# A change to a kernel

A Trainium2 kernel in Tile. Each change is traced through the code before it is run; then its result is given, and at the end why.

## The inputs

From the reference program:

~~~python
kernel_name = 'mk_hybrid_d1_jaxref_r4_fc7ed8'
~~~

The reference program's inputs, by name, type and shape:

~~~text
L0_attn_a_query: float32 [2, 1024, 512]
L0_attn_a_Wq: float32 [512, 512]
L0_attn_a_Wk: float32 [512, 512]
L0_attn_a_Wv: float32 [512, 512]
L0_attn_a_Wout: float32 [512, 512]
L0_attn_a_lambda_q1: float32 [16]
L0_attn_a_lambda_k1: float32 [16]
L0_attn_a_lambda_q2: float32 [16]
L0_attn_a_lambda_k2: float32 [16]
L0_attn_a_rms_weight: float32 [32]
L0_attn_b_ln_w: float32 [512]
L0_attn_b_ln_b: float32 [512]
L0_attn_b_W_in: float32 [512, 1536]
L0_attn_b_b_in: float32 [1536]
L0_attn_b_W_out: float32 [512, 512]
L0_attn_b_b_out: float32 [512]
L0_ffn_router_w: float32 [8, 512]
L0_ffn_down_w: float32 [8, 16, 512]
L0_ffn_up_w: float32 [8, 512, 16]
~~~

## The kernel

This version passes the check below.

~~~python
import math
from contextlib import ExitStack
import numpy as np
import concourse.bass as bass
import concourse.tile as tile
from concourse import mybir
from concourse.masks import make_identity
from concourse._compat import with_exitstack
F32 = mybir.dt.float32
AF = mybir.ActivationFunctionType
ALU = mybir.AluOpType
AX = mybir.AxisListType
PSUM = bass.MemoryType.PSUM
P = 128
NB, T, E = 2, 1024, 512
NT = NB * T
JT = T // P
NTILE = NT // P
EC = E // P
NH, HD = 16, 16
NQ = 4
NE, NI = 8, 16
LAMBDA_INIT = 0.8 - 0.6 * math.exp(-0.3 * 12)
EPS = 1e-5
NEG = -1e30
def constants():
    f = np.float32
    t = np.arange(T, dtype=f)
    def tiled(a):
        return np.ascontiguousarray(a.reshape(JT, P, -1).transpose(1, 0, 2).reshape(P, -1))
    inv = (f(1.0) / np.power(f(10000.0), np.arange(0, HD, 2, dtype=f) / f(HD))).astype(f)
    fr = np.outer(t, inv).astype(f)
    rope_a = np.concatenate([tiled(np.cos(fr)), tiled(np.sin(fr)), tiled(-np.sin(fr))], axis=1).astype(f)
    rot = E // 2
    inv = (f(1.0) / np.power(f(10000.0), np.arange(0, rot, 2, dtype=f) / f(rot))).astype(f)
    fr = (t[:, None] * inv[None, :]).astype(f)
    rope_b = np.concatenate([tiled(np.cos(fr)), tiled(np.sin(fr))], axis=1).astype(f)
    x = np.linspace(0.0, 1.0, T // 2 + 1)
    taps = np.fft.irfft(np.exp(-0.5 * (x / 0.15) ** 2), n=T)
    lag = (128 * np.arange(JT)[None, :, None] + np.arange(P)[None, None, :] - np.arange(P)[:, None, None]) % T
    filt_k = taps[lag].reshape(P, JT * P).astype(f)
    tri = np.tile(np.tril(np.ones((NE, NE), f), -1).reshape(1, -1), (P, 1))
    return {"c_rope_a": rope_a, "c_rope_b": rope_b, "c_filt": filt_k, "c_tri": tri}
@with_exitstack
def hybrid_layer_kernel(ctx: ExitStack, tc: tile.TileContext, i: dict, out: bass.AP):
    nc = tc.nc
    with tc.high_priority():
        nc.scalar.preload_act_table_set("natural_log_exp_and_others")
    const = ctx.enter_context(tc.tile_pool(name="const", bufs=1))
    stat = ctx.enter_context(tc.tile_pool(name="stat", bufs=4))
    x_dram = i["query"].rearrange("b (j p) e -> p (b j) e", p=P)
    out_v = out.rearrange("b (j p) e -> p (b j) e", p=P)
    ident = const.tile([P, P], F32, tag="ident", name="ident")
    make_identity(nc, ident)
    def rsqrt(v, n, key):
        r0 = stat.tile([P, n], F32, tag=f"r0_{n}", name=f"r0_{key}")
        nc.scalar.activation(r0, v, AF.Ln)
        nc.scalar.activation(r0, r0, AF.Exp, scale=-0.5)
        t = stat.tile([P, n], F32, tag=f"rt_{n}", name=f"rt_{key}")
        nc.vector.scalar_tensor_tensor(t, v, -0.5, r0, ALU.mult, ALU.mult)
        nc.vector.tensor_mul(t, t, r0)
        r = stat.tile([P, n], F32, tag=f"rr_{n}", name=f"rr_{key}")
        nc.vector.scalar_tensor_tensor(r, t, 1.5, r0, ALU.add, ALU.mult)
        return r
    def norm_stats(srcs, key):
        n = len(srcs)
        mv = stat.tile([P, n, 2], F32, tag=f"mv_{n}", name=f"mv_{key}")
        for k, s in enumerate(srcs):
            st = stat.tile([P, 6], F32, tag="bnst", name=f"bn_{key}_{k}")
            nc.vector.bn_stats(st, s)
            nc.vector.bn_aggr(mv[:, k, :], st)
        v = stat.tile([P, n], F32, tag=f"var_{n}", name=f"var_{key}")
        nc.vector.tensor_scalar_add(v, mv[:, :, 1], EPS)
        return mv, rsqrt(v, n, key)
    def normalize(dst, src, mv, rstd, k):
        nc.vector.tensor_scalar(
            dst, src, mv[:, k, 0:1], rstd[:, k : k + 1], ALU.subtract, ALU.mult
        )
    PLACE = [4, 5, 6, 7, 3, 2, 1, 0]
    late = ctx.enter_context(ExitStack())
    with ExitStack() as sa:
        keep = sa.enter_context(tc.tile_pool(name="keep", bufs=1))
        a_sb = [keep.tile([P, JT, E], F32, tag=f"a{b}", name=f"a_{b}") for b in range(NB)]
        wrms = keep.tile([P, 1], F32, tag="wrms", name="wrms")
        neg_lam = keep.tile([P, 1], F32, tag="neg_lam", name="neg_lam")
        with ExitStack() as sp:
            early = ExitStack()
            wa = early.enter_context(tc.tile_pool(name="wa", bufs=1, side="right"))
            proj = early.enter_context(tc.tile_pool(name="proj", bufs=2, side="right"))
            big = sp.enter_context(tc.tile_pool(name="big", bufs=1))
            tally = sp.enter_context(tc.tile_pool(name="tally", bufs=2))
            work = sp.enter_context(tc.tile_pool(name="work", bufs=2))
            ps_s = sp.enter_context(tc.tile_pool(name="ps_s", bufs=3, space=PSUM))
            ps_m = sp.enter_context(tc.tile_pool(name="ps_m", bufs=2, space=PSUM))
            def misc(name):
                return ps_m.tile([P, 512], F32, tag="misc", name=name)
            def spare(name):
                return ps_s.tile([P, 2, 512], F32, tag="s", name=name)[:, 0, :]
            xin = {}
            def load_x(n):
                xin[n] = proj.tile([P, E], F32, tag="xin", name=f"xin_{n}", bufs=4)
                nc.sync.dma_start(xin[n], x_dram[:, n, :])
            for n in range(4):
                load_x(n)
            rope_a = wa.tile([P, 3, JT, HD // 2], F32, tag="rope_a", name="rope_a_sb")
            nc.sync.dma_start(rope_a, i["c_rope_a"].rearrange("p (s j f) -> p s j f", s=3, j=JT))
            wqkv = wa.tile([P, EC, NQ, 384], F32, tag="wqkv", name="wqkv")
            for qt in range(NQ):
                for w, name in enumerate(("Wq", "Wk", "Wv")):
                    nc.sync.dma_start(
                        wqkv[:, :, qt, w * P : (w + 1) * P],
                        i[name][:, qt * P : (qt + 1) * P].rearrange("(c p) f -> p c f", p=P),
                    )
                if qt == 0:
                    for n in range(4, JT):
                        load_x(n)
            for k in range(4):
                nc.sync.dma_start(wrms[32 * k : 32 * k + 32, :], i["rms_weight"].rearrange("(p o) -> p o", o=1))
            lam_in = wa.tile([P, 4, HD], F32, tag="lam_in", name="lam_in")
            for k, name in enumerate(("lambda_q1", "lambda_q2", "lambda_k1", "lambda_k2")):
                nc.sync.dma_start(lam_in[:, k, :], i[name].partition_broadcast(P))
            wdr = const.tile([P, EC, P + NE], F32, tag="wdr", name="wdr_sb")
            nc.sync.dma_start(wdr, i["w_dr"].rearrange("(c p) f -> p c f", p=P))
            wup = const.tile([P, E], F32, tag="wup", name="wup_sb")
            nc.sync.dma_start(wup, i["w_up"])
            tri = const.tile([P, NE, NE], F32, tag="tri", name="tri_sb")
            nc.sync.dma_start(tri, i["c_tri"].rearrange("p (e f) -> p e f", e=NE))
            mask = big.tile([P, T], F32, tag="mask", name="mask")
            nc.gpsimd.memset(mask, 0.0)
            nc.gpsimd.affine_select(
                out=mask[:, T - P : T],
                in_=mask[:, T - P : T],
                compare_op=ALU.is_ge,
                fill=NEG,
                base=0,
                pattern=[[-1, P]],
                channel_multiplier=1,
            )
            qkpads = []
            for k in range(2):
                qp = wa.tile([P, 16, 32], F32, tag=f"qkpad{k}", name=f"qkpad{k}")
                nc.gpsimd.memset(qp, 0.0)
                qkpads.append(qp)
            vals = [big.tile([P, JT, P], F32, tag=f"v{k}", name=f"v{k}") for k in range(3)]
            lp = wa.tile([P, 2, HD], F32, tag="lp", name="lp")
            nc.vector.tensor_mul(lp, lam_in[:, 0:2, :], lam_in[:, 2:4, :])
            ls = wa.tile([P, 2], F32, tag="ls", name="ls")
            nc.vector.tensor_reduce(ls, lp, AX.X, ALU.add)
            nc.scalar.activation(ls, ls, AF.Exp)
            nc.vector.scalar_tensor_tensor(
                neg_lam, ls[:, 1:2], LAMBDA_INIT, ls[:, 0:1], ALU.subtract, ALU.subtract
            )
            nc.vector.tensor_scalar_mul(wrms, wrms, 1.0 - LAMBDA_INIT)
            xnT = {}
            def norm(b, g):
                xs = [xin[b * JT + 2 * g + k] for k in range(2)]
                mv, rstd = norm_stats(xs, f"a{b}_{g}")
                for k in range(2):
                    normalize(xs[k], xs[k], mv, rstd, k)
            def spread(b, j, bank):
                if j == 0:
                    xnT[b] = wa.tile([P, EC, T], F32, tag="xnT", name=f"xnT_{b}")
                xt = xin[b * JT + j]
                tp = bank(f"xnTp_{b}_{j}")
                for c in range(EC):
                    nc.tensor.transpose(tp[:, c * P : (c + 1) * P], xt[:, c * P : (c + 1) * P], ident)
                nc.scalar.copy(xnT[b][:, :, j * P : (j + 1) * P], tp.rearrange("p (c q) -> p c q", c=EC))
            qkT = {}
            COS, SIN, NSIN = range(3)
            def project(b, qt, j, bank, lo=0, hi=384):
                pp = bank(f"qkv_{b}_{qt}_{j}_{lo}")
                for c in range(EC):
                    nc.tensor.matmul(
                        pp[:, lo:hi],
                        xnT[b][:, c, j * P : (j + 1) * P],
                        wqkv[:, c, qt, lo:hi],
                        start=(c == 0),
                        stop=(c == EC - 1),
                    )
                if hi == 384:
                    nc.scalar.copy(vals[(b * NQ + qt) % 3][:, j, :], pp[:, 256:384])
                if lo == 256:
                    return
                key = f"{b}_{qt}_{j}"
                raw = proj.tile([P, 16, HD // 2, 2], F32, tag="raw", name=f"raw_{key}")
                nc.scalar.copy(raw, pp[:, 0:256].rearrange("p (g f s) -> p g f s", g=16, s=2))
                cos = rope_a[:, COS, j, None, :, None].to_broadcast([P, 16, HD // 2, 2])
                sin = rope_a[:, SIN, j, None, :].to_broadcast([P, 16, HD // 2])
                nsin = rope_a[:, NSIN, j, None, :].to_broadcast([P, 16, HD // 2])
                rb = proj.tile([P, 16, HD // 2, 2], F32, tag="rb", name=f"rb_{key}")
                nc.gpsimd.tensor_mul(rb[:, :, :, 0], raw[:, :, :, 1], nsin)
                nc.gpsimd.tensor_mul(rb[:, :, :, 1], raw[:, :, :, 0], sin)
                nc.gpsimd.tensor_mul(raw, raw, cos)
                nc.gpsimd.tensor_add(
                    qkpads[j % 2][:, :, 0:HD],
                    raw.rearrange("p g f s -> p g (f s)"),
                    rb.rearrange("p g f s -> p g (f s)"),
                )
            def turn(b, qt, j, bank):
                if j == 0:
                    qkT[b, qt] = big.tile([P, 2, 2, T], F32, tag="qkT", name=f"qkT_{b}_{qt}", bufs=2)
                tp = bank(f"qkTp_{b}_{qt}_{j}")
                qp = qkpads[j % 2]
                for c in range(4):
                    nc.tensor.transpose(
                        tp[:, c * P : (c + 1) * P],
                        qp[:, 4 * c : 4 * c + 4, :].rearrange("p g f -> p (g f)"),
                        ident,
                    )
                nc.scalar.copy(
                    qkT[b, qt][:, :, :, j * P : (j + 1) * P], tp.rearrange("p (s k q) -> p s k q", s=2, k=2)
                )
            PHASES = []
            for h in range(2):
                for e in range(4):
                    PHASES.append([(h, 7 - e, 5 * h + e, 0)] + ([(h, e - 1, 5 * h + e, 1)] if e else []))
            PHASES.insert(4, [(0, 3, 4, 1), (1, 3, 9, 1)])
            NP = len(PHASES)
            units = [(b, qt, blk) for b in range(NB) for qt in range(NQ) for blk in range(2)]
            NU = len(units)
            least, sums = {}, {}
            weights, turned = {}, {}
            held = {}
            def scores(n, ph):
                b, qt, blk = units[n]
                t = qkT[b, qt]
                rows = PHASES[ph]
                if ph == 0:
                    least[n] = tally.tile([P, 10, 2, 2], F32, tag="least", name=f"least_{n}")
                    sums[n] = [
                        tally.tile([P, 10, 2], F32, tag=f"sums{mm}", name=f"sums{mm}_{n}")
                        for mm in range(2)
                    ]
                    nc.gpsimd.memset(sums[n][0], 1.0)
                key = f"{n}_{ph}"
                s = [ps_s.tile([P, T], F32, tag="s", name=f"s{mm}_{key}") for mm in range(2)]
                ps = [
                    work.tile([P, T], F32, tag=f"p{mm}", name=f"p{mm}_{key}", bufs=(4, 2)[mm])
                    for mm in range(2)
                ]
                pieces, spans, at = [], [], 0
                for h, j, e, side in rows:
                    w = P * (j + 1)
                    spans.append((at, w, e, side))
                    for s0 in range(0, w, 512):
                        pieces.append((h, j, at + s0, s0, min(512, w - s0)))
                    at += w
                assert at == T
                for h, j, c0, s0, w in pieces:
                    for mm in range(2):
                        r0 = 64 * h + 32 * mm
                        nc.tensor.matmul(
                            s[mm][:, c0 : c0 + w],
                            t[r0 : r0 + HD, 0, blk, j * P : (j + 1) * P],
                            t[r0 : r0 + HD, 1, blk, s0 : s0 + w],
                            start=True,
                            stop=True,
                        )
                held[n, ph] = s, ps, spans
            def exponentials(n, ph):
                s, ps, spans = held[n, ph]
                for mm in range(2):
                    for c0, w, e, side in spans:
                        low = least[n][:, e, side, mm : mm + 1]
                        sv = s[mm][:, c0 : c0 + w]
                        nc.vector.tensor_tensor_reduce(
                            sv, sv, mask[:, T - w : T], -(HD**-0.5), 3.0e38, ALU.add, ALU.min, low
                        )
                    for c0, w, e, side in spans:
                        low = least[n][:, e, side, mm : mm + 1]
                        sv = s[mm][:, c0 : c0 + w]
                        nc.scalar.activation(
                            ps[mm][:, c0 : c0 + w],
                            sv,
                            AF.Exp,
                            bias=low,
                            scale=-1.0,
                            accum_out=sums[n][mm][:, e, side : side + 1],
                        )
            def join(n, ph):
                _, ps, spans = held.pop((n, ph))
                key = f"{n}_{ph}"
                (e0, i0), (e1, i1) = spans[0][2:], spans[-1][2:]
                if len(spans) == 1:
                    pick = (slice(None), slice(e0, e0 + 1), i0)
                elif e0 == e1:
                    pick = (slice(None), e0, slice(0, 2))
                else:
                    pick = (slice(None), slice(e0, e1 + 1, e1 - e0), 1)
                ratio = tally.tile([P, 2], F32, tag="ratio", name=f"ratio_{key}", bufs=4)
                rv = ratio[:, 0 : len(spans)]
                nc.vector.reciprocal(rv, sums[n][1][pick])
                nc.vector.scalar_tensor_tensor(rv, sums[n][0][pick], neg_lam, rv, ALU.mult, ALU.mult)
                for k, (c0, w, e, side) in enumerate(spans):
                    nc.vector.scalar_tensor_tensor(
                        ps[0][:, c0 : c0 + w],
                        ps[1][:, c0 : c0 + w],
                        ratio[:, k : k + 1],
                        ps[0][:, c0 : c0 + w],
                        ALU.mult,
                        ALU.add,
                    )
                weights[n, ph] = ps[0]
            def transpose(n, ph, half):
                if half == 0:
                    dt = work.tile([P, JT, P], F32, tag="dt", name=f"dt_{n}_{ph}", bufs=7)
                    k = 0
                    for h, j, _, _ in PHASES[ph]:
                        for kk in range(j + 1):
                            turned[n, h, j, kk] = (dt, k)
                            k += 1
                    weights[n, ph] = (weights[n, ph], dt)
                d, dt = weights[n, ph]
                tp = misc(f"dtp_{n}_{ph}_{half}")
                for k in range(4):
                    c0 = 512 * half + k * P
                    nc.tensor.transpose(tp[:, k * P : (k + 1) * P], d[:, c0 : c0 + P], ident)
                nc.scalar.copy(dt[:, 4 * half : 4 * half + 4, :], tp.rearrange("p (k q) -> p k q", k=4))
            def weigh(n, h):
                b, qt, blk = units[n]
                po = misc(f"po_{n}_{h}")
                col = 32 * (2 * blk + h)
                order = [[(7 - g, k) for k in range(8 - g)] + [(g, k) for k in range(g + 1)] for g in range(4)]
                for step in range(JT + 1):
                    for g in range(4):
                        j, k = order[g][step]
                        dt, at = turned[n, h, j, k]
                        c0 = 0 if j >= 4 else P
                        nc.tensor.matmul(
                            po[32 * g : 32 * g + 32, c0 : c0 + P],
                            vals[(b * NQ + qt) % 3][:, k, col : col + 32],
                            dt[:, at, :],
                            start=(k == 0),
                            stop=(k == j),
                            tile_position=(0, 32 * g),
                        )
                oT = work.tile([P, 2 * P], F32, tag="oT", name=f"oT_{n}_{h}")
                nc.scalar.copy(oT, po[:, 0 : 2 * P])
                turned[n, h] = oT
            def finish(n, h):
                key = f"{n}_{h}"
                oT = turned[n, h]
                tp = misc(f"oTp_{key}")
                for k in range(2):
                    nc.tensor.transpose(tp[:, k * P : (k + 1) * P], oT[:, k * P : (k + 1) * P], ident)
                turned[n, h] = tp
            def place(n, h):
                b, qt, blk = units[n]
                key = f"{n}_{h}"
                tp = turned[n, h]
                rec = tally.tile([P, 5, 2], F32, tag="rec", name=f"rec_{key}")
                nc.vector.reciprocal(rec, sums[n][0][:, 5 * h : 5 * h + 5, :])
                col = 32 * (4 * qt + 2 * blk + h)
                for side in range(2):
                    nc.vector.tensor_mul(
                        a_sb[b][:, 4 * side : 4 * side + 4, col : col + 32],
                        tp[:, side * P : (side + 1) * P].rearrange("p (g f) -> p g f", g=4),
                        rec[:, side : side + 4, side, None].to_broadcast([P, 4, 32]),
                    )
            small, large = {}, {}
            def at(which, t, what, *args):
                which.setdefault(t, []).append((what, args))
            def do(which, t):
                for what, args in which.pop(t, ()):
                    what(*args)
            for n in range(NU):
                t = n * NP
                nxt = n // 2 + 1
                if nxt < NB * NQ:
                    b, qt = divmod(nxt, NQ)
                    for k, (t_in, t_turn, t_v) in enumerate(((0, 3, 3), (1, 4, 4), (4, 6, 6), (5, 8, 8))):
                        j = 4 * (n % 2) + k
                        if qt == 0:
                            if j % 2 == 0:
                                for q in range(2):
                                    at(large, t + t_in - 12 + q, load_x, b * JT + j + q)
                                at(large, t + t_in - 4, norm, b, j // 2)
                            at(small, t + t_in - 1, spread, b, j, misc)
                        at(large, t + t_in, project, b, qt, j, misc, 0, 256)
                        at(large, t + t_v, project, b, qt, j, misc, 256, 384)
                        at(small, t + t_turn, turn, b, qt, j, misc)
                for h, (t_sum, t_end) in enumerate(((7, 8), (NP + 2, NP + 3))):
                    at(large, t + t_sum, weigh, n, h)
                    at(small, t + t_end, finish, n, h)
                    at(large, t + t_end, place, n, h)
            ordered = {mybir.EngineType.PE, mybir.EngineType.DVE, mybir.EngineType.Activation}
            with tc.manual_schedule(engines=ordered):
                for j in range(JT):
                    if j % 2 == 0:
                        norm(0, j // 2)
                    spread(0, j, spare)
                for j in range(JT + 1):
                    if j < JT:
                        project(0, 0, j, spare)
                    if j >= 1:
                        turn(0, 0, j - 1, spare)
                for t in range(NU * NP + 4):
                    now, last, old = (divmod(t - k, NP) if 0 <= t - k < NU * NP else None for k in range(3))
                    if now:
                        scores(*now)
                    if old:
                        transpose(*old, 0)
                        transpose(*old, 1)
                    do(small, t)
                    if now:
                        exponentials(*now)
                    if last:
                        join(*last)
                    do(large, t)
                    if t == (NU - 2) * NP:
                        early.close()
                        xpool = late.enter_context(
                            tc.tile_pool(name="xpool", bufs=1, side="right", reuse_waits="tile")
                        )
                        x_sb = xpool.tile([P, NTILE, E], F32, tag="x", name="x_sb")
                        for g in range(4):
                            nc.sync.dma_start(x_sb[:, 4 * g : 4 * g + 4, :], x_dram[:, 4 * g : 4 * g + 4, :])
                        mixw = sa.enter_context(
                            tc.tile_pool(name="mixw", bufs=1, side="right", reuse_waits="tile")
                        )
                        filt = mixw.tile([P, JT, P], F32, tag="filt", name="filt_sb")
                        nc.sync.dma_start(filt, i["c_filt"].rearrange("p (d q) -> p d q", d=JT))
                        wout = mixw.tile([P, EC, E], F32, tag="wout", name="wout_sb")
                        nc.sync.dma_start(wout, i["Wout"].rearrange("(c p) f -> p c f", p=P))
                        for c in range(EC):
                            nc.gpsimd.tensor_scalar_mul(wout[:, c, :], wout[:, c, :], wrms)
                assert not small and not large
        with ExitStack() as sb:
            wb = sb.enter_context(tc.tile_pool(name="wb", bufs=1, reuse_waits="tile"))
            work = sb.enter_context(tc.tile_pool(name="workb", bufs=2, reuse_waits="tile"))
            ps_w = sb.enter_context(tc.tile_pool(name="ps_w", bufs=6, space=PSUM))
            ps_t = sb.enter_context(tc.tile_pool(name="ps_t", bufs=2, space=PSUM))
            def load_b(name, src, shape):
                t = wb.tile(shape, F32, tag=name, name=f"{name}_sb")
                nc.sync.dma_start(t, src)
                return t
            win = wb.tile([P, EC, 3 * E], F32, tag="win", name="win_sb")
            for c in range(EC):
                nc.sync.dma_start(win[:, c, :], i["W_in"][c * P : (c + 1) * P, :])
            lnw = load_b("lnw", i["ln_w"].rearrange("(c p) -> p c", p=P), [P, EC])
            lnb = load_b("lnb", i["ln_b"].rearrange("(c p) -> p c", p=P), [P, EC])
            rope_b = load_b(
                "rope_b", i["c_rope_b"].rearrange("p (s j f) -> p s j f", s=2, j=JT), [P, 2, JT, E // 4]
            )
            wob = load_b("wob", i["W_out"].rearrange("(c p) f -> p c f", p=P), [P, EC, E])
            bias = wb.tile([P, 3 * E], F32, tag="bias", name="bias_sb")
            nc.sync.dma_start(bias, i["b_in"].partition_broadcast(P))
            bout = wb.tile([P, E], F32, tag="bout", name="bout_sb")
            nc.sync.dma_start(bout, i["b_out"].partition_broadcast(P))
            one = wb.tile([P, 1], F32, tag="one", name="one")
            nc.gpsimd.memset(one, 1.0)
            def wide(name):
                return ps_w.tile([P, 512], F32, tag="wide", name=name)
            def w2k(name, tag, bufs=2):
                return work.tile([P, E], F32, tag=tag, name=name, bufs=bufs)
            def transposed(dst, src, key):
                tp = ps_t.tile([P, 512], F32, tag="tp", name=f"tp_{key}")
                for c in range(EC):
                    nc.tensor.transpose(tp[:, c * P : (c + 1) * P], src[:, c * P : (c + 1) * P], ident)
                nc.scalar.copy(dst, tp.rearrange("p (c q) -> p c q", c=EC))
            def moments(n, key):
                st = stat.tile([P, 6], F32, tag="bnst", name=f"bn_{key}")
                nc.vector.bn_stats(st, x_sb[:, n, :])
                mv = stat.tile([P, 2], F32, tag="mv", name=f"mv_{key}")
                nc.vector.bn_aggr(mv, st)
                return mv
            ys, yns, yTs = {}, {}, {}
            def filtered(n):
                b, j = divmod(n, JT)
                y = wide(f"y_{n}")
                for k in range(JT):
                    nc.tensor.matmul(
                        y, filt[:, (j - k) % JT, :], a_sb[b][:, PLACE[k], :], start=(k == 0), stop=(k == JT - 1)
                    )
                sq = w2k(f"sq_{n}", "sq", bufs=1)
                nc.scalar.activation(sq, y, AF.Square)
                ms = stat.tile([P, NH], F32, tag="ms", name=f"ms_{n}")
                nc.vector.tensor_reduce(ms, sq.rearrange("p (h f) -> p h f", h=NH), AX.X, ALU.add)
                nc.vector.tensor_scalar(ms, ms, 1.0 / (2 * HD), EPS, ALU.mult, ALU.add)
                r = rsqrt(ms, NH, f"m{n}")
                yns[n] = w2k(f"yn_{n}", "yn", bufs=1)
                nc.vector.tensor_mul(
                    yns[n].rearrange("p (h f) -> p h f", h=NH),
                    y.rearrange("p (h f) -> p h f", h=NH),
                    r[:, :, None].to_broadcast([P, NH, 2 * HD]),
                )
            def mixed(n):
                yT = work.tile([P, EC, P], F32, tag="yT", name=f"yT_{n}", bufs=1)
                transposed(yT, yns[n], f"y{n}")
                yTs[n] = yT
            def projected(n):
                z = wide(f"z_{n}")
                for c in range(EC):
                    nc.tensor.matmul(z, yTs[n][:, c, :], wout[:, c, :], start=(c == 0), stop=(c == EC - 1))
                nc.vector.tensor_add(x_sb[:, n, :], x_sb[:, n, :], z)
            xTs, acts = {}, {}
            def expert_in(ns, which):
                key = f"f{which}_{ns[0]}"
                g = len(ns)
                mv = stat.tile([P, g, 2], F32, tag=f"mv_{g}", name=f"mv_{key}")
                for k, n in enumerate(ns):
                    st = stat.tile([P, 6], F32, tag="bnst", name=f"bn_{key}_{k}")
                    nc.vector.bn_stats(st, x_sb[:, n, :])
                    nc.vector.bn_aggr(mv[:, k, :], st)
                v = stat.tile([P, g], F32, tag=f"var_{g}", name=f"var_{key}")
                nc.vector.tensor_scalar_add(v, mv[:, :, 1], EPS)
                r = rsqrt(v, g, key)
                for k, n in enumerate(ns):
                    xn = w2k(f"xn_{key}_{k}", "xn")
                    engine = nc.gpsimd if g > 1 and k % 2 else nc.vector
                    engine.tensor_scalar(
                        xn, x_sb[:, n, :], mv[:, k, 0:1], r[:, k : k + 1], ALU.subtract, ALU.mult
                    )
                    xTs[n] = work.tile([P, EC, P], F32, tag="fxT", name=f"xT_{key}_{k}", bufs=4)
                    transposed(xTs[n], xn, f"{key}_{k}")
            def expert_mid(ns, which):
                key = f"f{which}_{ns[0]}"
                g = len(ns)
                sg = work.tile([P, 4, P], F32, tag="sg", name=f"sg_{key}")[:, 0:g, :]
                mx = stat.tile([P, g], F32, tag=f"mx_{g}", name=f"mx_{key}")
                w = stat.tile([P, g, NE], F32, tag=f"gw_{g}", name=f"gw_{key}")
                banks = []
                for k0 in range(0, g, 2):
                    part = ns[k0 : k0 + 2]
                    hr = wide(f"hr_{key}_{k0}")[:, 0 : len(part) * (P + NE)]
                    hr = hr.rearrange("p (k f) -> p k f", k=len(part))
                    for k, n in enumerate(part):
                        xT = xTs.pop(n)
                        for c in range(EC):
                            nc.tensor.matmul(
                                hr[:, k, :], xT[:, c, :], wdr[:, c, :], start=(c == 0), stop=(c == EC - 1)
                            )
                    banks.append((slice(k0, k0 + len(part)), hr[:, :, 0:P], hr[:, :, P : P + NE]))
                for ks, h, logits in banks:
                    nc.vector.tensor_scalar_max(sg[:, ks, :], h, -88.0)
                    nc.vector.tensor_reduce(mx[:, ks], logits, AX.X, ALU.max)
                    nc.vector.tensor_sub(
                        w[:, ks, :], logits, mx[:, ks, None].to_broadcast([P, ks.stop - ks.start, NE])
                    )
                nc.scalar.activation(w, w, AF.Exp)
                nc.scalar.activation(sg, sg, AF.Exp, scale=-1.0)
                nc.scalar.activation(sg, sg, AF.Ln, bias=one)
                nc.scalar.activation(sg, sg, AF.Exp, scale=-1.0)
                sm = stat.tile([P, g], F32, tag=f"sm_{g}", name=f"sm_{key}")
                nc.vector.tensor_reduce(sm, w, AX.X, ALU.add)
                nc.vector.reciprocal(sm, sm)
                nc.vector.tensor_mul(w, w, sm[:, :, None].to_broadcast([P, g, NE]))
                other = w[:, :, None, :].to_broadcast([P, g, NE, NE])
                own = w[:, :, :, None].to_broadcast([P, g, NE, NE])
                both = work.tile([P, 2, 4, NE, NE], F32, tag="xn", name=f"ranks_{key}")
                gt, eq = both[:, 0, 0:g], both[:, 1, 0:g]
                nc.vector.tensor_tensor(gt, other, own, ALU.is_gt)
                nc.vector.tensor_tensor(eq, other, own, ALU.is_equal)
                nc.vector.tensor_mul(eq, eq, tri[:, None, :, :].to_broadcast([P, g, NE, NE]))
                nc.vector.tensor_add(gt, gt, eq)
                rank = stat.tile([P, g, NE], F32, tag=f"rank_{g}", name=f"rank_{key}")
                nc.vector.tensor_reduce(rank, gt, AX.X, ALU.add)
                gate = stat.tile([P, g, NE], F32, tag=f"gate_{g}", name=f"gate_{key}")
                nc.vector.scalar_tensor_tensor(gate, rank, 1.5, w, ALU.is_lt, ALU.mult)
                for ks, h, _ in banks:
                    nc.vector.tensor_mul(sg[:, ks, :], sg[:, ks, :], h)
                sgv = sg.rearrange("p k (e f) -> p k e f", e=NE)
                nc.vector.tensor_mul(sgv, sgv, gate[:, :, :, None].to_broadcast([P, g, NE, NI]))
                acts[key] = sg
            def expert_out(ns, which):
                key = f"f{which}_{ns[0]}"
                g = len(ns)
                sg = acts.pop(key)
                tp = ps_t.tile([P, 4, P], F32, tag="tp", name=f"atp_{key}")[:, 0:g, :]
                for k in range(g):
                    nc.tensor.transpose(tp[:, k, :], sg[:, k, :], ident)
                aT = work.tile([P, 4, P], F32, tag="aT", name=f"aT_{key}", bufs=1)[:, 0:g, :]
                nc.scalar.copy(aT, tp)
                for k, n in enumerate(ns):
                    po = wide(f"po_{key}_{k}")
                    nc.tensor.matmul(po, aT[:, k, :], wup, start=True, stop=True)
                    nc.vector.tensor_add(x_sb[:, n, :], x_sb[:, n, :], po)
                    if which == 1:
                        nc.sync.dma_start(out_v[:, n, :], x_sb[:, n, :])
            def prepare():
                lnb_w = work.tile([P, EC, P], F32, tag="hT", name="lnb_w", bufs=1)
                nc.vector.tensor_copy(lnb_w, lnb[:, :, None].to_broadcast([P, EC, P]))
                for s in range(3):
                    pb = wide(f"pbias_{s}")
                    for c in range(EC):
                        nc.tensor.matmul(
                            pb, lnb_w[:, c, :], win[:, c, s * E : (s + 1) * E], start=(c == 0), stop=(c == EC - 1)
                        )
                    nc.vector.tensor_add(bias[:, s * E : (s + 1) * E], bias[:, s * E : (s + 1) * E], pb)
                for c in range(EC):
                    nc.gpsimd.tensor_scalar_mul(win[:, c, :], win[:, c, :], lnw[:, c : c + 1])
            hTs, qkvs, QTs, acc, wss = {}, {}, {}, {}, {}
            def attn_in(n):
                key = f"b{n}"
                mv = moments(n, key)
                v = stat.tile([P, 2], F32, tag="var_b", name=f"var_{key}")
                nc.vector.tensor_scalar_add(v[:, 0:1], mv[:, 1:2], EPS)
                nc.vector.tensor_scalar(v[:, 1:2], mv[:, 1:2], 1.0 + EPS, EPS * EPS, ALU.mult, ALU.add)
                r = rsqrt(v, 2, key)
                hn = w2k(f"hn_{key}", "hn", bufs=1)
                nc.vector.tensor_scalar(hn, x_sb[:, n, :], mv[:, 0:1], r[:, 1:2], ALU.subtract, ALU.mult)
                hTs[n] = work.tile([P, EC, P], F32, tag="hT", name=f"hT_{key}", bufs=1)
                transposed(hTs[n], hn, key)
                xb = w2k(f"xb_{key}", "xn")
                nc.gpsimd.tensor_scalar(xb, x_sb[:, n, :], mv[:, 0:1], r[:, 0:1], ALU.subtract, ALU.mult)
                nc.gpsimd.tensor_add(xb, xb, bout)
                nc.gpsimd.tensor_add(x_sb[:, n, :], x_sb[:, n, :], xb)
            def rope(t, j, key):
                left = t[:, 0 : E // 2].rearrange("p (f s) -> p f s", s=2)
                cos = rope_b[:, 0, j, :, None].to_broadcast([P, E // 4, 2])
                sin = rope_b[:, 1, j, :]
                ra = work.tile([P, E // 4, 2], F32, tag="ra", name=f"ra_{key}")
                rb = work.tile([P, E // 4, 2], F32, tag="rb", name=f"rb_{key}")
                nc.vector.tensor_mul(ra, left, cos)
                nc.vector.scalar_tensor_tensor(rb[:, :, 0], left[:, :, 1], -1.0, sin, ALU.mult, ALU.mult)
                nc.gpsimd.tensor_mul(rb[:, :, 1], left[:, :, 0], sin)
                nc.gpsimd.tensor_add(left, ra, rb)
            def attn_qkv(n, s):
                b, j = divmod(n, JT)
                key = f"{'qkv'[s]}{n}"
                pq = wide(f"pq_{key}")
                for c in range(EC):
                    nc.tensor.matmul(
                        pq, hTs[n][:, c, :], win[:, c, s * E : (s + 1) * E], start=(c == 0), stop=(c == EC - 1)
                    )
                t = qkvs[n, s] = w2k(f"qkv_{key}", f"qkv{s}", bufs=1 + (s < 2))
                nc.vector.tensor_add(t, pq, bias[:, s * E : (s + 1) * E])
                if s < 2:
                    rope(t, j, key)
                if s == 1:
                    n2 = stat.tile([P, 1], F32, tag="n2", name=f"n2_{n}")
                    sq = w2k(f"ksq_{n}", "sq", bufs=1)
                    nc.scalar.activation(sq, t, AF.Square, accum_out=n2)
                    qkvs[n, "rn"] = rsqrt(n2, 1, f"n{n}")
                if s == 2:
                    nc.gpsimd.tensor_mul(t, t, qkvs[n, 1])
                    rn = qkvs[n, "rn"]
                    if j == 0:
                        acc[b] = work.tile([P, E], F32, tag="acc", name=f"acc_{b}", bufs=1)
                        nc.vector.tensor_scalar_mul(acc[b], t, rn)
                    else:
                        nc.vector.scalar_tensor_tensor(acc[b], t, rn, acc[b], ALU.mult, ALU.add)
            def attn_q(n):
                QTs[n] = work.tile([P, EC, P], F32, tag="QT", name=f"QT_{n}", bufs=10)
                transposed(QTs[n], qkvs[n, 0], f"q{n}")
            def attn_sum(b):
                pc = wide(f"pc_{b}")
                for c in range(EC):
                    nc.tensor.matmul(pc[:, c : c + 1], acc[b][:, c * P : (c + 1) * P], one, start=True, stop=True)
                col = stat.tile([P, EC], F32, tag="acol", name=f"acol_{b}")
                nc.vector.tensor_copy(col, pc[:, 0:EC])
                wss[b] = work.tile([P, EC, E], F32, tag="ws", name=f"ws_{b}", bufs=1)
                for c in range(EC):
                    nc.vector.tensor_scalar_mul(wss[b][:, c, :], wob[:, c, :], col[:, c : c + 1])
            def attn_out(n):
                py = wide(f"py_{n}")
                for c in range(EC):
                    nc.tensor.matmul(py, QTs[n][:, c, :], wss[n // JT][:, c, :], start=(c == 0), stop=(c == EC - 1))
                nc.vector.tensor_add(x_sb[:, n, :], x_sb[:, n, :], py)
            with tc.manual_schedule(engines={mybir.EngineType.PE}):
                group = [[4 * g + k for k in range(4)] for g in range(4)]
                for t in range(NTILE + 4):
                    def due(what, lag, *args, listed=False):
                        n = t - lag
                        if 0 <= n < NTILE:
                            what([n] if listed else n, *args)
                    due(mixed, 1)
                    due(filtered, 0)
                    due(expert_out, 3, 0, listed=True)
                    if t == 17:
                        expert_out(group[0], 1)
                    due(attn_qkv, 4, 1)
                    due(expert_in, 2, 0, listed=True)
                    if t == 2:
                        prepare()
                    if t == 16:
                        expert_in(group[0], 1)
                    due(attn_qkv, 4, 0)
                    due(expert_mid, 2, 0, listed=True)
                    if t == 12:
                        attn_sum(0)
                        attn_out(0)
                    if 12 <= t < 19:
                        attn_out(t - 11)
                    if t == 16:
                        expert_mid(group[0], 1)
                    if t == 19:
                        expert_in(group[1], 1)
                    due(attn_qkv, 4, 2)
                    due(projected, 1)
                    due(attn_in, 3)
                    due(attn_q, 4)
                expert_mid(group[1], 1)
                attn_sum(1)
                expert_out(group[1], 1)
                for n in range(8, 14):
                    attn_out(n)
                expert_in(group[2], 1)
                for n in range(14, 16):
                    attn_out(n)
                expert_mid(group[2], 1)
                expert_in(group[3], 1)
                expert_out(group[2], 1)
                expert_mid(group[3], 1)
                expert_out(group[3], 1)
def kernel(**inputs):
    import concourse.bacc as bacc
    from concourse.bass_utils import run_bass_kernel_spmd
    src = {k: np.asarray(v) for k, v in inputs.items()}
    arrays = {}
    for name in ("query", "Wq", "Wk", "Wv", "Wout", "lambda_q1", "lambda_k1", "lambda_q2", "lambda_k2", "rms_weight"):
        arrays[name] = src["L0_attn_a_" + name]
    for name in ("ln_w", "ln_b", "W_in", "b_in", "W_out", "b_out"):
        arrays[name] = src["L0_attn_b_" + name]
    arrays["w_dr"] = np.concatenate(
        [src["L0_ffn_down_w"].reshape(NE * NI, E).T, src["L0_ffn_router_w"].T], axis=1
    )
    arrays["w_up"] = src["L0_ffn_up_w"].transpose(0, 2, 1).reshape(NE * NI, E)
    arrays.update(constants())
    arrays = {"in_" + k: np.ascontiguousarray(v) for k, v in arrays.items()}
    nc = bacc.Bacc("TRN2", target_bir_lowering=False, num_devices=1)
    args = {
        k[3:]: nc.dram_tensor(k, a.shape, mybir.dt.from_np(a.dtype), kind="ExternalInput").ap()
        for k, a in arrays.items()
    }
    out = nc.dram_tensor("out_dram", (NB, T, E), F32, kind="ExternalOutput").ap()
    with tile.TileContext(nc) as tc:
        hybrid_layer_kernel(tc, args, out)
    r = run_bass_kernel_spmd(nc, [arrays], core_ids=[0])
    return r.results[0]["out_dram"]
~~~

## The check

Each version is built for the chip and then run in the instruction-level simulator with its race detector on. The run must end, and the outputs must be finite and agree with the reference within bounds. A version can fail by a data race, a semaphore race, a deadlock, NaN or inf, wrong values, a read of memory that it has not written, or a refusal by the build. The simulator fills memory that was never written with NaN and refuses most reads of bytes that still belong to an earlier tile. Tile gives a tile its slot at its first write; tiles of one tag take their slots in the order in which the code first writes them, while other ready work may be reordered; a deadlock over slots is found when the kernel is built.

## Change 1, to the kernel above

~~~diff
--- before.py
+++ after.py
@@ -493,8 +493,8 @@
                 for c in range(EC):
                     nc.tensor.matmul(z, yTs[n][:, c, :], wout[:, c, :], start=(c == 0), stop=(c == EC - 1))
                 nc.vector.tensor_add(x_sb[:, n, :], x_sb[:, n, :], z)
-            xTs, acts = {}, {}
-            def expert_in(ns, which):
+            xns, xTs, hidden, acts = {}, {}, {}, {}
+            def expert_norm(ns, which):
                 key = f"f{which}_{ns[0]}"
                 g = len(ns)
                 mv = stat.tile([P, g, 2], F32, tag=f"mv_{g}", name=f"mv_{key}")
@@ -511,16 +511,16 @@
                     engine.tensor_scalar(
                         xn, x_sb[:, n, :], mv[:, k, 0:1], r[:, k : k + 1], ALU.subtract, ALU.mult
                     )
-                    xTs[n] = work.tile([P, EC, P], F32, tag="fxT", name=f"xT_{key}_{k}", bufs=4)
-                    transposed(xTs[n], xn, f"{key}_{k}")
-            def expert_mid(ns, which):
+                    xns[n] = xn
+            def expert_turn(ns, which):
+                for n in ns:
+                    key = f"f{which}_{n}"
+                    xTs[n] = work.tile([P, EC, P], F32, tag="fxT", name=f"xT_{key}", bufs=4)
+                    transposed(xTs[n], xns.pop(n), key)
+            def expert_hidden(ns, which):
                 key = f"f{which}_{ns[0]}"
-                g = len(ns)
-                sg = work.tile([P, 4, P], F32, tag="sg", name=f"sg_{key}")[:, 0:g, :]
-                mx = stat.tile([P, g], F32, tag=f"mx_{g}", name=f"mx_{key}")
-                w = stat.tile([P, g, NE], F32, tag=f"gw_{g}", name=f"gw_{key}")
-                banks = []
-                for k0 in range(0, g, 2):
+                hidden[key] = banks = []
+                for k0 in range(0, len(ns), 2):
                     part = ns[k0 : k0 + 2]
                     hr = wide(f"hr_{key}_{k0}")[:, 0 : len(part) * (P + NE)]
                     hr = hr.rearrange("p (k f) -> p k f", k=len(part))
@@ -531,6 +531,13 @@
                                 hr[:, k, :], xT[:, c, :], wdr[:, c, :], start=(c == 0), stop=(c == EC - 1)
                             )
                     banks.append((slice(k0, k0 + len(part)), hr[:, :, 0:P], hr[:, :, P : P + NE]))
+            def expert_gate(ns, which):
+                key = f"f{which}_{ns[0]}"
+                g = len(ns)
+                banks = hidden.pop(key)
+                sg = work.tile([P, 4, P], F32, tag="sg", name=f"sg_{key}")[:, 0:g, :]
+                mx = stat.tile([P, g], F32, tag=f"mx_{g}", name=f"mx_{key}")
+                w = stat.tile([P, g, NE], F32, tag=f"gw_{g}", name=f"gw_{key}")
                 for ks, h, logits in banks:
                     nc.vector.tensor_scalar_max(sg[:, ks, :], h, -88.0)
                     nc.vector.tensor_reduce(mx[:, ks], logits, AX.X, ALU.max)
@@ -589,8 +596,8 @@
                     nc.vector.tensor_add(bias[:, s * E : (s + 1) * E], bias[:, s * E : (s + 1) * E], pb)
                 for c in range(EC):
                     nc.gpsimd.tensor_scalar_mul(win[:, c, :], win[:, c, :], lnw[:, c : c + 1])
-            hTs, qkvs, QTs, acc, wss = {}, {}, {}, {}, {}
-            def attn_in(n):
+            hns, hTs, qkvs, QTs, acc, wss = {}, {}, {}, {}, {}, {}
+            def attn_norm(n):
                 key = f"b{n}"
                 mv = moments(n, key)
                 v = stat.tile([P, 2], F32, tag="var_b", name=f"var_{key}")
@@ -599,12 +606,14 @@
                 r = rsqrt(v, 2, key)
                 hn = w2k(f"hn_{key}", "hn", bufs=1)
                 nc.vector.tensor_scalar(hn, x_sb[:, n, :], mv[:, 0:1], r[:, 1:2], ALU.subtract, ALU.mult)
-                hTs[n] = work.tile([P, EC, P], F32, tag="hT", name=f"hT_{key}", bufs=1)
-                transposed(hTs[n], hn, key)
+                hns[n] = hn
                 xb = w2k(f"xb_{key}", "xn")
                 nc.gpsimd.tensor_scalar(xb, x_sb[:, n, :], mv[:, 0:1], r[:, 0:1], ALU.subtract, ALU.mult)
                 nc.gpsimd.tensor_add(xb, xb, bout)
                 nc.gpsimd.tensor_add(x_sb[:, n, :], x_sb[:, n, :], xb)
+            def attn_turn(n):
+                hTs[n] = work.tile([P, EC, P], F32, tag="hT", name=f"hT_b{n}", bufs=1)
+                transposed(hTs[n], hns.pop(n), f"b{n}")
             def rope(t, j, key):
                 left = t[:, 0 : E // 2].rearrange("p (f s) -> p f s", s=2)
                 cos = rope_b[:, 0, j, :, None].to_broadcast([P, E // 4, 2])
@@ -618,6 +627,11 @@
             def attn_qkv(n, s):
                 b, j = divmod(n, JT)
                 key = f"{'qkv'[s]}{n}"
+                if s == 2:
+                    n2 = stat.tile([P, 1], F32, tag="n2", name=f"n2_{n}")
+                    sq = w2k(f"ksq_{n}", "sq", bufs=1)
+                    nc.scalar.activation(sq, qkvs[n, 1], AF.Square, accum_out=n2)
+                    rn = rsqrt(n2, 1, f"n{n}")
                 pq = wide(f"pq_{key}")
                 for c in range(EC):
                     nc.tensor.matmul(
@@ -627,14 +641,8 @@
                 nc.vector.tensor_add(t, pq, bias[:, s * E : (s + 1) * E])
                 if s < 2:
                     rope(t, j, key)
-                if s == 1:
-                    n2 = stat.tile([P, 1], F32, tag="n2", name=f"n2_{n}")
-                    sq = w2k(f"ksq_{n}", "sq", bufs=1)
-                    nc.scalar.activation(sq, t, AF.Square, accum_out=n2)
-                    qkvs[n, "rn"] = rsqrt(n2, 1, f"n{n}")
                 if s == 2:
                     nc.gpsimd.tensor_mul(t, t, qkvs[n, 1])
-                    rn = qkvs[n, "rn"]
                     if j == 0:
                         acc[b] = work.tile([P, E], F32, tag="acc", name=f"acc_{b}", bufs=1)
                         nc.vector.tensor_scalar_mul(acc[b], t, rn)
@@ -657,51 +665,66 @@
                 for c in range(EC):
                     nc.tensor.matmul(py, QTs[n][:, c, :], wss[n // JT][:, c, :], start=(c == 0), stop=(c == EC - 1))
                 nc.vector.tensor_add(x_sb[:, n, :], x_sb[:, n, :], py)
-            with tc.manual_schedule(engines={mybir.EngineType.PE}):
+            with tc.manual_schedule(engines=ordered):
                 group = [[4 * g + k for k in range(4)] for g in range(4)]
                 for t in range(NTILE + 4):
                     def due(what, lag, *args, listed=False):
                         n = t - lag
                         if 0 <= n < NTILE:
                             what([n] if listed else n, *args)
+                    due(expert_norm, 2, 0, listed=True)
+                    due(filtered, 0)
                     due(mixed, 1)
-                    due(filtered, 0)
                     due(expert_out, 3, 0, listed=True)
                     if t == 17:
                         expert_out(group[0], 1)
+                    due(attn_norm, 3)
                     due(attn_qkv, 4, 1)
-                    due(expert_in, 2, 0, listed=True)
+                    due(expert_turn, 2, 0, listed=True)
                     if t == 2:
                         prepare()
+                    due(attn_qkv, 4, 0)
+                    due(expert_hidden, 2, 0, listed=True)
                     if t == 16:
-                        expert_in(group[0], 1)
-                    due(attn_qkv, 4, 0)
-                    due(expert_mid, 2, 0, listed=True)
+                        expert_norm(group[0], 1)
+                        expert_turn(group[0], 1)
                     if t == 12:
                         attn_sum(0)
                         attn_out(0)
                     if 12 <= t < 19:
                         attn_out(t - 11)
+                    due(expert_gate, 2, 0, listed=True)
                     if t == 16:
-                        expert_mid(group[0], 1)
+                        expert_hidden(group[0], 1)
+                    due(attn_qkv, 4, 2)
+                    if t == 16:
+                        expert_gate(group[0], 1)
+                    due(projected, 1)
+                    due(attn_turn, 3)
+                    due(attn_q, 4)
+                    if t == 18:
+                        expert_norm(group[1], 1)
                     if t == 19:
-                        expert_in(group[1], 1)
-                    due(attn_qkv, 4, 2)
-                    due(projected, 1)
-                    due(attn_in, 3)
-                    due(attn_q, 4)
-                expert_mid(group[1], 1)
+                        expert_turn(group[1], 1)
+                expert_hidden(group[1], 1)
                 attn_sum(1)
+                expert_gate(group[1], 1)
+                for n in range(8, 12):
+                    attn_out(n)
                 expert_out(group[1], 1)
-                for n in range(8, 14):
-                    attn_out(n)
-                expert_in(group[2], 1)
-                for n in range(14, 16):
-                    attn_out(n)
-                expert_mid(group[2], 1)
-                expert_in(group[3], 1)
+                expert_norm(group[2], 1)
+                attn_out(12)
+                attn_out(13)
+                expert_turn(group[2], 1)
+                expert_hidden(group[2], 1)
+                attn_out(14)
+                attn_out(15)
+                expert_gate(group[2], 1)
+                expert_norm(group[3], 1)
                 expert_out(group[2], 1)
-                expert_mid(group[3], 1)
+                expert_turn(group[3], 1)
+                expert_hidden(group[3], 1)
+                expert_gate(group[3], 1)
                 expert_out(group[3], 1)
 def kernel(**inputs):
     import concourse.bacc as bacc
~~~

### Trace

1. Hunks in order.
- Hunk 1 splits `expert_in` into `expert_norm` (stats and the normalise into tag "xn") and `expert_turn` (transposes through ps_t into "fxT"). It also splits `expert_mid` into `expert_hidden` (wide banks) and `expert_gate`.
- `xns` and `hidden` carry tiles between the halves.
- `attn_in` becomes `attn_norm` (tags "hn", "xn") and `attn_turn` (tag "hT").
- The key norm (`n2`, "sq", rsqrt) moves from s == 1 to the head of s == 2 in `attn_qkv`.
- The final schedule changes from `engines={mybir.EngineType.PE}` to `engines=ordered`, and the calls are reordered.

2. Names first. `ordered` is set earlier in the same function as `{PE, DVE, Activation}`, so it is in scope. `xns[n]` is stored in `expert_norm` and popped in `expert_turn`. `hidden[key]` is stored under `f"f{which}_{ns[0]}"` and popped under the same key. `hns[n]` goes from `attn_norm` to `attn_turn`. `rn` is now a local set under s == 2 and used under s == 2. Every name has a writer before its reader.

3. What the new schedule pins: PE, DVE and ACT each run in program order, where formerly only PE did. A DVE write that waits for a slot therefore holds back every later DVE instruction. Each single- or double-buffered tag needs the question: does the slot's release depend on PE or ACT work that itself needs a later DVE instruction?

4. Tag "yn", bufs=1. `filtered(t)` now comes before `mixed(t-1)`, so the write of yn(t) precedes in program order the transposes that read yn(t-1). At t=1, DVE reaches `nc.vector.tensor_mul(yns[n]...` and waits for PE's transposes of yn(0). On PE these follow the y(1) matmuls directly. They need yn(0), already written, and a ps_t bank; any ACT copy that must free one is earlier in program order. ACT's Square, Ln and Exp for filtered(1) need only DVE instructions ahead of the waiting one. The PE transposes can run, so the wait ends. The same holds at t=8 and t=15.

5. Tags "hn" and "hT", bufs=1. At t=10, `attn_norm(7)` writes hn, and `attn_turn(7)` reads it at the end of the same iteration, after `attn_qkv(6, 1)`, `(6, 0)` and `(6, 2)` have read hT(6). Those PE reads come before the ACT copy into hT(7). The next hn write is at t=11. There is no loop here.

6. Key norm at s == 2. It reads `qkvs[n, 1]` after Pool's `nc.gpsimd.tensor_add(left, ra, rb)`, an earlier access to the same tile, which Tile tracks. The later `tensor_mul(t, t, qkvs[n, 1])` is unaffected. "sq" has one slot shared with `filtered`; each tile's last access, on DVE or ACT, precedes the next write.

7. Wide banks: 6. hr(t-2) stays live from `expert_hidden` to `expert_gate`. At t=16 hr(14) overlaps one py; the two g0 banks then overlap one pq. The count stays below 6.

8. Tag "xn", bufs=2 by `def w2k(name, tag, bufs=2)`, steady state. In iteration t the order of first writes is xn(t-2), xb(t-3), ranks(t-2). xn(t-2) is released by the PE `expert_turn` of the same iteration, before `expert_gate` writes ranks. The PE work ahead of that turn is mixed, expert_out and qkv(t-4, 1). Their DVE inputs are: yn(t-1), the gated sg from the previous iteration, and earlier results. xb waits for ranks(t-3), whose readers are earlier on DVE. This holds.

9. Tag "xn" with a group of four, t=16. `expert_norm(group[0], 1)` writes four tiles in two slots: k=0 on DVE, k=1 on Pool, k=2 on DVE, k=3 on Pool. The k=2 write waits for the transposes of k=0 in `expert_turn(group[0], 1)`. That is the next PE work after `expert_hidden(14)`, which does not need DVE beyond k=2. PE transposes k=0, the slot is released, and k=2 proceeds; k=3 follows likewise after k=1. It stalls but drains.

10. Same tag, t=18 and 19: here the two halves are separated.
`if t == 18: expert_norm(group[1], 1)` and `if t == 19: expert_turn(group[1], 1)`.
At the end of t=18 the tiles for n=4 (k=0, DVE) and n=5 (k=1, Pool, from `engine = nc.gpsimd if g > 1 and k % 2 else nc.vector`) fill both slots. n=6 (k=2) is a DVE write and needs one of them back. Their only readers are the transposes in `expert_turn(group[1], 1)`, the last call of t=19.

11. What does PE have to do before that turn? At t=19, `due(attn_qkv, 4, ...)` gives n=15, which is below NTILE, so it runs for s=1, 0, 2. Then `due(attn_q, 4)` runs `transposed(QTs[15], qkvs[15, 0], "q15")` on PE, ahead of the turn. The source tile `qkvs[15, 0]` is written by `nc.vector.tensor_add(t, pq, bias[...])` in `attn_qkv(15, 0)` at t=19, followed by rope. That add is a DVE instruction placed after the k=2 normalise of t=18.

12. The loop closes: the DVE k=2 write waits for the release of xn n=4 or n=5; that waits for PE's `expert_turn`; that is behind PE's `attn_q(15)`; that needs the DVE add for `qkvs[15, 0]`; that is behind the k=2 write in the pinned DVE order. Could another slot free up? No: "xn" has two slots, with both held by n=4 and n=5. If k=1 were late, the order of first writes within the tag still places it before k=2. Could DVE skip ahead? DVE is in `ordered`, and this is exactly what the change added.

13. The remainder, briefly. After the loop, `expert_norm(group[2], 1)` is followed on PE by attn_out(12) and attn_out(13), whose inputs QT and ws are already made. Their wide banks are the next question: the two py banks fit among six, and their evacuating DVE adds come after the waiting k=2. PE needs banks only for these two before the turn, while earlier ones drain ahead of k=2. That place drains. For group[3], `expert_out(group[2], 1)` takes four po banks whose adds follow the stalled k=2. The hr banks of group[2] are freed by the earlier gate, so four fit in six and PE reaches the turn. Only the group[1] place closes a cycle.

14. Weighing. No race or uninitialised read appears; Tile's tracked dependencies cover the moved reads. The cycle in step 12 does not depend on timing: four tiles in two slots, with a PE instruction between that needs later DVE work. The forecast is a deadlock over slots of tag "xn", met when the kernel is built.

Verdict before the run: it deadlocks (chance of passing: 4 in 100).

### Result

The version deadlocked.

~~~text
DeadlockException: Deadlock detected!
Tile xn_f1_4_2_11493 (needed by I-11494, InstTensorScalarPtr from kernel.py::511) is waiting for a slot of tag 'xn' of pool 'workb' (bufs=2); all of that tag's slots are held by xn_f1_4_0_11489, xn_f1_4_1_11491.
If the tiles on a line above must be live at the same time, raise bufs= for their tag or give some of them another tag.
  line 750, in kernel: with tile.TileContext(nc) as tc:
~~~

## Trying a fix

Steps 10 to 12 found it: xn_f1_4_0 and xn_f1_4_1 hold both slots of 'xn' (bufs=2), and I-11494 is the k=2 normalise of group[1]. The repair must put no PE work needing later DVE results between that group's norm and turn, as at t == 16.

~~~diff
--- before.py
+++ after.py
@@ -703,7 +703,6 @@
                     due(attn_turn, 3)
                     due(attn_q, 4)
-                    if t == 18:
+                    if t == 19:
                         expert_norm(group[1], 1)
-                    if t == 19:
                         expert_turn(group[1], 1)
                 expert_hidden(group[1], 1)
~~~

The DVE add for `qkvs[15, 0]` now precedes the k=2 normalise, so PE can pass `attn_q(15)` and transpose k=0, which frees a slot. Buffers and operands stay the same. The remaining risk is the tail, which the first deadlock could hide: group[2] needs two wide banks before its turn and group[3] needs four, against six. Both fit by count, so a pass is likely. Chance of passing: 88 in 100.

The patched version passed the check.

The run confirms that the moved norm removes the deadlock and that the tail builds and passes with its group[2] and group[3] halves still apart; the patched version was not run on a chip. It cures the fault for the check and gives up the early start of group[1]'s norm at t=18. "The repair must put no PE work" is too strong: a repair may also raise `bufs=`, as the message says.

## Why change 1 failed

The deciding rule comes from the check's text and the code: a tile takes its slot at its first write, and an engine in `ordered` cannot pass a write that waits for one. A norm of four tiles in two slots therefore needs PE to reach its turn without later DVE work. Before the change, `expert_in` normalised and transposed tile by tile, and the schedule around that loop pinned only PE.

On a chip. The build stops while the instructions are being ordered, so no program exists and nothing reaches a chip.

The trace in hindsight. Steps 10 to 12 decided it, and the message bears out the waiting tile and both holders; the part played by PE is read from the code.

Step 8 is false in one list: "The PE work ahead of that turn is mixed, expert_out and qkv(t-4, 1)". The matmuls of `filtered(t)` also come ahead, first of all. They read `filt` and `a_sb`, so its conclusion stands. Step 1 credits both splits to hunk 1, which only renames `expert_in` and adds the dictionaries; `expert_turn` and `expert_hidden` come in hunk 2 and `expert_gate` in hunk 3, and nothing rests on it.

The failing build got past group[0] at t=16, as step 9 said. The patched version leaves the calls for group[2] and group[3] as the change wrote them and passes, which bears out step 13's reading that those places drain.

To carry over. When a stage is split into a producer and a consumer half and more engines get a fixed order, count the tiles the first half writes against the tag's slots. If they exceed it, check whether the consumer's engine must first run something that needs later work of the producer's engine.
